# A change to a kernel

A Trainium2 kernel in raw Bass. Each change is traced through the code before it is run; then its result is given, and at the end why.

## The inputs

From the reference program:

~~~python
kernel_name = 'mk_recurrent_d1_jaxref_r8_94d95e'
~~~

The reference program's inputs, by name, type and shape:

~~~text
L0_attn_x: float32 [4, 512, 256]
L0_attn_Wq: float32 [256, 2048]
L0_attn_Wk: float32 [256, 512]
L0_attn_Wv: float32 [256, 512]
L0_attn_Wo: float32 [2048, 256]
L0_ffn_gate_w: float32 [16, 256]
L0_ffn_w_gate_up: float32 [16, 256, 352]
L0_ffn_w_down: float32 [16, 176, 256]
L0_ffn_shared_gate_up: float32 [256, 704]
L0_ffn_shared_down: float32 [352, 256]
~~~

## The kernel

This version passes the check below. Parts that the changes do not touch are left out, as marked.

~~~python
from contextlib import ExitStack
import concourse.bass as bass
from concourse import mybir
F32 = mybir.dt.float32
F16 = mybir.dt.float16
BF16 = mybir.dt.bfloat16
U32 = mybir.dt.uint32
ACT = mybir.ActivationFunctionType
ALU = mybir.AluOpType
AX = mybir.AxisListType
P = 128
B, S, D = 4, 512, 256
KC = D // P
TOK = B * S
NT = TOK // P
QT = S // P
NH, NKV, DH = 16, 4, 128
GH = NH // NKV
NG = B * NKV
E_ROUTED, INTER, TOP_K = 16, 176, 2
E_SHARED = 2
HC = INTER // 2
GU = 2 * INTER
WG, WD = KC * GU, 2 * D
WE = WG + WD
R_TILES = (TOP_K * TOK + E_ROUTED * (P - 1)) // P
R_TILES = -(-R_TILES // 4) * 4
# ... lines 28 to 32 left out
STEPS = SH_STEPS + R_TILES
FILLS = 4
GROUP = 4
BACK = 2
GROUPS = NT // BACK
EARLY = 4
# ... lines 39 to 43 left out
PT_UNIT_COLS = [(0, 512), (512, 512), (1024, 256)]
# ... lines 45 to 56 left out
class Round:
    def __init__(self, i, kind):
        self.i, self.first, self.last = i, kind == "first", kind == "last"
        self.prologue = kind == "prologue"
        self.second, self.third = kind == "second", kind == "third"
# ... lines 62 to 75 left out
    def head(self, j):
        return self.i * GH + j
# ... lines 78 to 82 left out
PROLOGUE, EPILOGUE = Round(-1, "prologue"), Round(NG, "epilogue")
ATTENTION_ITEMS = EPILOGUE.base + len(ITEMS_EPILOGUE)
class Step:
    def __init__(self, n, like, enters):
# ... lines 87 to 92 left out
        first = STEPS - BACK * EARLY
# ... lines 94 to 113 left out
def build(nc, x, wq, wk, wv, wo, gate_t, w_gate_up, w_down, shared_gu, shared_down, rope, ident, mask, iota, tri, rows, digits, out):
    with ExitStack() as ctx:
        def sb(name, shape, dt):
            return ctx.enter_context(nc.sbuf_tensor(name, shape, dt))
        def sem(name):
            return ctx.enter_context(nc.semaphore(name))
# ... lines 120 to 125 left out
        iota_f = sb("iota_f", [P, R_TILES], F32)
        digit = sb("digit", [1, R_TILES], F32)
        tab = sb("tab", [P, 4, S], F32)
        s_sb = sb("s_sb", [P, NT * D], F32)
        row_id = sb("row_id", [P, TOP_K * NT + R_TILES // FILLS], F32)
# ... lines 131 to 144 left out
        topi = sb("topi", [P, NT, 8], U32)
        topf = sb("topf", [P, NT, 2], F32)
        sel = [sb(f"sel{n}", [P, NT, E_ROUTED], F32) for n in range(TOP_K)]
        sel_b = sb("sel_b", [P, NT * E_ROUTED], BF16)
        prob = sb("prob", [P, NT, E_ROUTED], F32)
# ... lines 150 to 161 stand in the diff
        slot_to = sb("slot_to", [P, NT, TOP_K], F32)
        tags = sb("tags", [P, NT, TOP_K, 2], F32)
        tiles = sb("tiles", [P, E_ROUTED], F32)
        tiles_to = sb("tiles_to", [P, E_ROUTED], F32)
        offset = sb("offset", [P, E_ROUTED], F32)
        slot = logit
        tile_e = sb("tile_e", [1, R_TILES], F32)
        group_e = sb("group_e", [1, R_TILES // GROUP], F32)
        group_u = sb("group_u", [1, R_TILES // GROUP], U32)
        meta = sb("meta", [P, R_TILES, 2], F32)
        row_u = sb("row_u", [P, R_TILES], U32)
        NSTG, SCOLS = 6, 1024
        stage = sb("stage", [P, NSTG * SCOLS], F32)
        ERING = 5
        shared_s = [sb("shared_hi", [P, E_SHARED * WE], F16), sb("shared_lo", [P, E_SHARED * WE], BF16)]
        ARENA = 102400
        arena = sb("arena", [P, ARENA // 4], F32)
        taken = [0]
        def carve(cols, dt):
            size = 4 if dt == F32 else 2
            a = taken[0]
            taken[0] = a + cols * size // 4
            assert taken[0] * 4 <= ARENA
            return arena[:, a:taken[0]] if dt == F32 else arena[:, a:taken[0]].bitcast(dt)
        def split(cols):
            return [carve(cols, F16), carve(cols, BF16)]
        wkv_s, wq_s, wo_s = split(2 * KC * 512), split(KC * 2048), split(NH * D)
        qT, kT, v_s = split(GH * S), split(S), split(S)
        rot_a = [carve(S, F32) for _ in range(3)]
        rot_b = [carve(S, F32) for _ in range(3)]
        probs = [carve(PCOLS, F32) for _ in range(2)]
# ... lines 193 to 198 stand in the diff
        ys = carve(4 * D, F32).rearrange("p (r d) -> p r d", r=4)
        sg = carve(2 * INTER, F32).rearrange("p (r n) -> p r n", r=2)
        hid = carve(2 * INTER, F32).rearrange("p (r n) -> p r n", r=2)
        hT = [w[0:HC, :].rearrange("p (r n) -> p r n", r=4) for w in split(4 * 2 * P)]
        AHEAD = 2
        assert 4 * taken[0] + AHEAD * 2 * WE <= 2 * 2 * (2 * KC * 512 + KC * 2048)
        expert_at = arena[:, taken[0]:]
        expert_s = split(E_ROUTED * WE)
# ... lines 207 to 210 left out
        x_back = stage[:, 0:NT * D].rearrange("p (t d) -> p t d", d=D)
        back = expert_at[:, 0:NT * TOP_K * D].rearrange("p (t k d) -> p t k d", t=NT, k=TOP_K)
        xs_dram = nc.dram_tensor("xs_dram", (R_TILES * P, DX), F32).ap()
        ys_dram = nc.dram_tensor("ys_dram", ((TOP_K * NT + R_TILES) * P, D), F32).ap()
# ... lines 215 to 217 left out
        xnT_bank = bank[6:8]
        x_in, ident_in, const_in, tab_in, gate_in = [sem("x_in0"), sem("x_in1"), sem("x_in2")], sem("ident_in"), sem("const_in"), sem("tab_in"), sem("gate_in")
        stage_in = [sem(f"stage_in{n}") for n in range(NSTG)]
        const_cast, zeroed, filled, fill_out, mask_zero = sem("const_cast"), sem("zeroed"), sem("filled"), sem("fill_out"), sem("mask_zero")
# ... lines 222 to 228 stand in the diff
        pt_ps, pt_hi, pt_lo = sem("pt_ps"), sem("pt_hi"), sem("pt_lo")
        pv, o_hi, o_lo = sem("pv"), sem("o_hi"), sem("o_lo")
        misc_ps, misc_free = sem("misc_ps"), sem("misc_free")
        rot_add, rot_hi, rot_lo, v_hi = sem("rot_add"), sem("rot_hi"), sem("rot_lo"), sem("v_hi")
        shared_in, shared_hi, shared_w = sem("shared_in"), sem("shared_hi"), sem("shared_w")
        expert_in = [sem(f"expert_in{n}") for n in range(ERING)]
        expert_hi, even_lo, odd_lo = sem("expert_hi"), sem("even_lo"), sem("odd_lo")
        xs_in = [sem(f"xs_in{n}") for n in range(4)]
        ys_out = [sem(f"ys_out{n}") for n in range(4)]
        xT_ps, xT_hi, xT_lo, ys_ready = sem("xT_ps"), sem("xT_hi"), sem("xT_lo"), sem("ys_ready")
        gu_ps, silued, hidden, hT_ps, hT_hi, hT_lo, down_ps, y_done = (
            sem("gu_ps"), sem("silued"), sem("hidden"), sem("hT_ps"), sem("hT_hi"), sem("hT_lo"), sem("down_ps"), sem("y_done"))
        back_in = [sem(f"back_in{n}") for n in range(GROUPS)]
        x_again = sem("x_again")
        pair_sum, ffn_sum, gate_act, gated, summed, stored = sem("pair_sum"), sem("ffn_sum"), sem("gate_act"), sem("gated"), sem("summed"), sem("stored")
# ... lines 244 to 247 left out
        def w_split(n):
            name = W_CHUNKS[n]
            dst = {"k": wkv_s, "v": wkv_s, "q": wq_s, "o": wo_s}[name[0]]
            at = {"k": 0, "v": 1}[name] if len(name) == 1 else int(name[1])
            return [t[:, at * SCOLS:(at + 1) * SCOLS] for t in dst]
        def w_stage(n):
            return stage[:, n % NSTG * SCOLS:(n % NSTG + 1) * SCOLS]
        LN_TILES = (slice(0, QT), slice(QT, 2 * QT), slice(2 * QT, NT))
        FILL_TILES = R_TILES // FILLS
        SCATTERED = 16 * TOP_K * NT
# ... lines 258 to 263 stand in the diff
                ins = engine.tensor_tensor(expert_s[1][rows_, at + a:at + b], stage[rows_, st + a:st + b],
                                           expert_s[0][rows_, at + a:at + b], ALU.subtract)
            return ins
        block = ctx.enter_context(nc.Block())
        @block.sync
        def _(sp):
            x_t, x_at = x.rearrange("b (t p) d -> p (b t) d", p=P), x_sb.rearrange("p (t d) -> p t d", d=D)
            def load_weights(n):
                name = W_CHUNKS[n]
                if name[0] == "o":
                    host = wo[int(name[1]) * GH * DH:(int(name[1]) + 1) * GH * DH, :].rearrange("(h p) n -> p h n", p=P)
                else:
                    host = {"k": wk, "v": wv, "q": wq}[name[0]].rearrange("(c p) n -> p c n", p=P)
                    if name[0] == "q":
                        host = host[:, :, int(name[1]) * GH * DH:(int(name[1]) + 1) * GH * DH]
                if n >= NSTG:
                    sp.wait_ge(w_lo, n - NSTG + 1)
                sp.dma_start(w_stage(n).rearrange("p (c n) -> p c n", n=host.shape[2]), host).then_inc(stage_in[n % NSTG], 16)
            def load_x(g):
                sp.dma_start(x_at[:, LN_TILES[g]], x_t[:, LN_TILES[g]]).then_inc(x_in[g], 16)
            load_x(0)
            sp.dma_start(ident_f[:], ident).then_inc(ident_in, 16)
# ... lines 286 to 288 left out
            sp.dma_start(tab[:], rope.rearrange("a p s -> p a s")).then_inc(tab_in, 16)
            for n in range(2, W_FIRST):
                load_weights(n)
            for dst, host in ((mask_f, mask), (tri_f, tri), (iota_f[:], iota), (row_id[:], rows), (digit[:], digits)):
                sp.dma_start(dst, host).then_inc(const_in, 16)
# ... lines 294 to 296 left out
            sp.wait_ge(filled, 1)
            xs_tiles = xs_dram.rearrange("(t p) d -> p t d", p=P)
            for c in range(FILLS):
# ... lines 300 to 314 stand in the diff
                sp.dma_start(stage[:, at:at + WG].rearrange("p (c n) -> p c n", c=KC),
                             w_gate_up[e].rearrange("(c p) n -> p c n", p=P)).then_inc(expert_in[e % ERING], 16)
                sp.dma_start(stage[0:HC, at + WG:at + WE].rearrange("p (c n) -> p c n", c=2),
                             w_down[e].rearrange("(c p) n -> p c n", p=HC)).then_inc(expert_in[e % ERING], 16)
                if e == ERING - 1:
                    sp.wait_ge(scattered, SCATTERED)
                    sp.dma_start(meta[:], xs_tiles[:, :, D:DX]).then_inc(meta_in, 16)
            def load_rows(m, k):
                sp.dma_start(xs[:, k, :], xs_dram[bass.ds(m * P, P), 0:D]).then_inc(xs_in[k], 16)
            sp.wait_ge(gu_ps, 1)
            for m in range(4):
                load_rows(m, m)
            with sp.Fori(1, R_TILES // 4) as r:
                for k in range(4):
                    sp.wait_ge(xT_ps, r * 4 + k - 3)
                    load_rows(r * 4 + k, k)
            sp.wait_ge(even_lo, E_ROUTED // 2)
            sp.wait_ge(odd_lo, E_ROUTED // 2)
            sp.dma_start(x_back, x_t).then_inc(x_again, 16)
            sp.wait_ge(down_ps, ROUTED_END)
            for n in range(4):
                sp.wait_ge(ys_out[n], 16 * (R_TILES // 4))
            ys_t = ys_dram[0:TOP_K * TOK, :].rearrange("(t p k) d -> p t k d", p=P, k=TOP_K)
            for g in range(GROUPS):
                t = slice(g * BACK, (g + 1) * BACK)
                sp.dma_start(back[:, t], ys_t[:, t]).then_inc(back_in[g], 16)
            out_t = out.rearrange("b (t p) d -> p (b t) d", p=P)
            for g in range(GROUPS):
                sp.wait_ge(summed, g + 1)
                t = slice(g * BACK, (g + 1) * BACK)
                sp.dma_start(out_t[:, t], s_sb[:, t.start * D:t.stop * D].rearrange("p (t d) -> p t d", d=D)).then_inc(stored, 16)
            sp.wait_ge(stored, 16 * GROUPS)
        @block.gpsimd
        def _(pool):
# ... lines 349 to 352 left out
            def weights_lo(n):
                hi, lo = w_split(n)
                pool.wait_ge(w_hi, n + 1)
                pool.tensor_tensor(lo, w_stage(n), hi, ALU.subtract).then_inc(w_lo, 1)
            for n in range(3):
                weights_lo(n)
            def rotate_sum(name, item, bufs=ROT_BUF):
                buf = bufs[name]
                pool.wait_ge(misc_free, item)
                pool.tensor_tensor(rot_a[buf], rot_a[buf], rot_b[buf], ALU.add).then_inc(rot_add, 1)
            def rotate_lo(name, count, bufs=ROT_BUF):
# ... lines 364 to 366 left out
                pool.wait_ge(rot_hi, count)
                pool.tensor_tensor(dst, rot_a[buf], hi, ALU.subtract).then_inc(rot_lo, 1)
            def divide(h, par):
                pool.wait_ge(inverted, h + 1)
                for qt in range(QT):
                    pr = probs[par][:, P_AT[qt]:P_AT[qt] + (qt + 1) * P]
                    ins = pool.tensor_tensor(pr, pr, rinv[:, par, qt:qt + 1].to_broadcast([P, (qt + 1) * P]), ALU.mult)
# ... lines 374 to 438 left out
            for g in range(GROUPS):
# ... lines 440 to 442 left out
                pool.tensor_tensor(back[:, t, 0, :], back[:, t, 0, :], back[:, t, 1, :], ALU.add).then_inc(pair_sum, 1)
                pool.wait_ge(y_done, NT + (g + 1) * BACK)
                pool.wait_ge(pair_sum, g + 1)
                pool.tensor_tensor(y, y, back[:, t, 0, :], ALU.add).then_inc(ffn_sum, 1)
        @block.scalar
        def _(act):
            act.dma_start(gate_f[:], gate_t.rearrange("(c p) e -> p c e", p=P)).then_inc(gate_in, 16)
            act.wait_ge(gate_in, 16)
            act.copy(gate_s[0][:], gate_f[:].rearrange("p c e -> p (c e)")).then_inc(const_cast, 1)
# ... lines 452 to 454 left out
            def weights_hi(n):
                act.wait_ge(stage_in[n % NSTG], 16 * (n // NSTG + 1))
                act.copy(w_split(n)[0], w_stage(n)).then_inc(w_hi, 1)
# ... lines 458 to 463 left out
            def xnT_hi_part(b, c, ps):
                act.copy(xnT[0][:, c * TOK + b * S:c * TOK + (b + 1) * S], ps).then_inc(xnT_hi, 1)
# ... lines 466 to 476 left out
            act.copy(ident_b[:], ident_f[:]).then_inc(const_cast, 1)
            weights_hi(2)
            weights_hi(3)
            def rotate_hi(name, count, bufs=ROT_BUF):
                act.wait_ge(rot_add, count)
                dst = kT[0] if name == "k" else qT[0][:, int(name[1]) * S:(int(name[1]) + 1) * S]
                act.copy(dst, rot_a[bufs[name]]).then_inc(rot_hi, 1)
            def value_hi(rd):
                act.wait_ge(misc_ps, rd.item("v"))
                act.copy(v_s[0], misc_bank[rd.bank("v")][:]).then_inc(v_hi, 1)
# ... lines 487 to 495 left out
            def probs_hi(h, j, units):
                for u in units:
                    at, cols = PT_UNIT_COLS[u]
                    act.wait_ge(pt_ps, h * 3 + u + 1)
                    act.copy(pT[j % 2][0][:, at:at + cols], pt_bank[(3 * j + u) % 2][:, 0:cols]).then_inc(pt_hi, 1)
            def set_out(t):
                act.wait_ge(slots_ready, 1)
                if not isinstance(t, int) or t > 0:
                    act.wait_ge(scattered, t * (16 * TOP_K))
                for n in range(TOP_K):
                    act.copy(rows_out[:, n, 0:D], xn[:, bass.ds(t * D, D)])
                act.copy(rows_out[:, :, D:DX], tags[:, bass.ds(t, 1)].rearrange("p o n w -> p (o n) w"))
                act.copy(slot_now[:], slot_to[:, bass.ds(t, 1)].rearrange("p o n -> p (o n)")).then_inc(rows_ready, 1)
            def output_hi(rd, j):
                act.wait_ge(pv, rd.head(j) + 1)
                act.copy(oT[0][:, o_cols(rd, j)], o_bank[:]).then_inc(o_hi, 1)
            rotate_hi("q0", PROLOGUE.rot("q0"))
            act.wait_ge(const_in, 16 * 5)
            act.copy(mask_b[:, S - P:S], mask_f).then_inc(const_cast, 1)
            act.copy(tri_b[:], tri_f).then_inc(const_cast, 1)
# ... lines 516 to 519 left out
            normalise(2)
            rotate_hi("q2", PROLOGUE.rot("q2"), ROT_BUF_PROLOGUE)
            def x_items_hi(rd, slot):
                for name in X_ITEMS[slot]:
# ... lines 524 to 533 stand in the diff
                    if rd.second and j == 1:
                        act.wait_ge(rt_shift, 1)
                        act.activation(prob[:], prob[:], ACT.Exp).then_inc(rt_exp, 1)
# ... lines 537 to 544 stand in the diff
                        value_hi(rd)
                        probs_hi(rd.head(j), j, (2,))
                        if rd.tile() is not None:
                            set_out(rd.tile())
                    else:
                        probs_hi(rd.head(j), j, (0, 1))
                        exponentials(h, par)
                        if not rd.last:
                            rotate_hi(f"q{j - 1}", rd.rot(f"q{j - 1}"))
                        probs_hi(rd.head(j), j, (2,))
                    if rd.first:
                        x_items_hi(rd, j)
                        if j == 0:
# ... lines 558 to 565 stand in the diff
                if not rd.last:
                    rotate_hi("k", rd.rot("k"))
                probs_hi(rd.head(3), 3, (0, 1))
                output_hi(rd, 2)
                if rd.last:
                    set_out(NT - 2)
                else:
                    exponentials(rd.head(GH), 0)
                    rotate_hi("q2", rd.rot("q2"))
                probs_hi(rd.head(3), 3, (2,))
            round_(Round(0, "first"))
            round_(Round(1, "second"))
# ... lines 578 to 581 left out
            round_(Round(NG - 1, "last"))
            output_hi(EPILOGUE, -1)
            def expert_hi_part(e):
                act.wait_ge(expert_in[e % ERING], 32 * (e // ERING + 1))
                if e == AHEAD:
                    act.wait_ge(misc_free, ATTENTION_ITEMS)
                at, st = e * WE, e % ERING * WE
                act.copy(expert_s[0][:, at:at + WG], stage[:, st:st + WG])
                act.copy(expert_s[0][0:HC, at + WG:at + WE], stage[0:HC, st + WG:st + WE]).then_inc(expert_hi, 1)
# ... lines 591 to 593 left out
            def step(st):
# ... lines 595 to 605 left out
                if st.t:
                    act.wait_ge(hT_ps, n)
                    act.copy(hT[0][:, st.ring(4, 1), :], hT_bank[st.ring(2, 1)][0:HC, 0:2 * P]).then_inc(hT_hi, 1)
                if st.rows:
                    act.wait_ge(xT_ps, st.tile(-2) + 1)
                    act.copy(xT[st.ring(2)][0], xT_bank[st.ring(2)][:, 0:KC * P]).then_inc(xT_hi, 1)
                if st.like == SH_FIRST - 2:
                    act.wait_ge(meta_in, 16)
                    act.copy(row_u[:], meta[:, :, 1]).then_inc(rows_known, 1)
# ... lines 615 to 629 left out
        def _(dve):
            chain = [0]
            def then(ins):
                chain[0] += 1
                ins.then_inc(rt, 1)
                dve.wait_ge(rt, chain[0])
            dve.wait_ge(const_cast, 1)
            dve.tensor_tensor(gate_s[1][:], gate_f[:].rearrange("p c e -> p (c e)"), gate_s[0][:], ALU.subtract).then_inc(gate_lo, 1)
            def variances(g):
# ... lines 639 to 646 left out
                dve.tensor_scalar(var[:, LN_TILES[g]], mv[:, LN_TILES[g], 1], EPS, None, ALU.add).then_inc(var_ready, 1)
# ... lines 648 to 655 left out
            def normalise(b):
                for t in range(b * QT, (b + 1) * QT):
                    ins = dve.tensor_scalar(xn_t[:, t, :], x_sb[:, t * D:(t + 1) * D], mv[:, t, 0:1], rstd[:, t:t + 1],
                                            ALU.subtract, ALU.mult)
                ins.then_inc(xn_first, 1)
            def shifts(g):
                t = LN_TILES[g]
                then(dve.tensor_tensor(shift[:, t], mv[:, t, 0], rstd[:, t], ALU.mult))
                dve.tensor_scalar(shift[:, t], shift[:, t], -1.0, None, ALU.mult).then_inc(scaled, 1)
            def xnT_lo_part(b, c, ps):
                at = c * TOK + b * S
                dve.wait_ge(xnT_hi, b * KC + c + 1)
                return dve.tensor_tensor(xnT[1][:, at:at + S], ps, xnT[0][:, at:at + S], ALU.subtract)
# ... lines 669 to 680 left out
            def over_e(ap):
                return ap.rearrange("p (t o) -> p t o", o=1).to_broadcast(TE)
            def over_t(ap):
                return ap.rearrange("p (o e) -> p o e", o=1).to_broadcast(TE)
            def route(part):
                if part == 0:
                    for t in range(NT):
                        ins = dve.max(top[:, t, :], logit[:, t, :])
                    then(ins)
                    dve.tensor_tensor(prob[:], logit[:], top[:, :, 0:1].to_broadcast(TE), ALU.subtract).then_inc(rt_shift, 1)
                if part == 1:
# ... lines 692 to 708 stand in the diff
                        dve.tensor_copy(tags[:, :, n, 1], row_id[:, n * NT:(n + 1) * NT])
            def place(rd, part):
                if part == 0:
                    rank_bank = misc_bank[rd.bank("rank")]
                    dve.wait_ge(misc_ps, rd.item("rank"))
                    ranks = rank_bank[:, 0:NT * E_ROUTED].rearrange("p (t e) -> p t e", e=E_ROUTED)
                    counts = rank_bank[:, NT * E_ROUTED:2 * NT * E_ROUTED].rearrange("p (t e) -> p e t", e=E_ROUTED)
                    then(dve.tensor_copy(count, counts))
                    flat = count.rearrange("p e t -> p (e t)")
                    then(dve.tensor_tensor_scan(total[:].rearrange("p e t -> p (e t)"), flat, flat, 0.0, ALU.add, ALU.max))
                    then(dve.tensor_tensor(count, total[:], count, ALU.subtract))
                    dve.tensor_tensor(slot[:], ranks, count.rearrange("p e t -> p t e"), ALU.add).then_inc(misc_free, 1)
                if part == 1:
                    dve.wait_ge(misc_free, rd.base)
                    dve.memset(ends[:, 0:1], 0.0)
                    dve.tensor_scalar(steps128[:], iota_f[:, 0:E_ROUTED], float(P), None, ALU.mult)
                    then(dve.tensor_copy(ends[:, 1:E_ROUTED + 1], total[:, :, NT - 1]))
                    then(dve.tensor_tensor(held[:], ends[:, 1:E_ROUTED + 1], ends[:, 0:E_ROUTED], ALU.subtract))
                    EM = [P, E_ROUTED, E_ROUTED]
                    over = compare[:, 0:E_ROUTED * E_ROUTED].rearrange("p (e m) -> p e m", m=E_ROUTED)
                    then(dve.tensor_tensor(over, held[:].rearrange("p (e o) -> p e o", o=1).to_broadcast(EM),
                                           steps128[:].rearrange("p (o m) -> p o m", o=1).to_broadcast(EM), ALU.is_gt))
                    then(dve.tensor_reduce(tiles[:], over, AX.X, ALU.add))
                    then(dve.tensor_tensor_scan(tiles_to[:], tiles[:], tiles[:], 0.0, ALU.add, ALU.max))
                    then(dve.tensor_tensor(offset[:], tiles_to[:], tiles[:], ALU.subtract))
                if part == 2:
                    then(dve.scalar_tensor_tensor(out=offset[:], in0=offset[:], scalar=float(P), in1=ends[:, 0:E_ROUTED],
                                                  op0=ALU.mult, op1=ALU.subtract))
                    then(dve.tensor_tensor(slot[:], slot[:], over_t(offset[:]), ALU.add))
                    for n in range(TOP_K):
                        ins = dve.tensor_tensor(pick[n][:], sel[n][:], slot[:], ALU.mult)
# ... lines 740 to 756 stand in the diff
                dve.wait_ge(misc_ps, item)
                if freed is not None:
                    dve.wait_ge(rot_lo, freed)
                dve.tensor_tensor(rot_a[buf], ps[:], tab[:, cos, :], ALU.mult)
                half = DH // 2
                if inverted_head is not None:
                    invert_sums(*inverted_head)
                dve.tensor_tensor(rot_b[buf][0:half, :], ps[half:DH, :], tab[half:DH, sin, :], ALU.mult)
                dve.tensor_tensor(rot_b[buf][half:DH, :], ps[0:half, :], tab[0:half, sin, :], ALU.mult).then_inc(misc_free, 1)
            def value_lo(rd):
                dve.wait_ge(v_hi, rd.i + 1)
                dve.tensor_tensor(v_s[1], misc_bank[rd.bank("v")][:], v_s[0], ALU.subtract).then_inc(misc_free, 1)
            def row_max(h, par, units=(0, 1, 2)):
                for u in units:
                    unit = SCORE_UNITS[u]
                    dve.wait_ge(scores, h * 3 + u + 1)
                    dve.tensor_tensor(waited[:, par, u:u + 1], one[:], one[:], ALU.mult)
                    for qt, col in unit:
                        n = (qt + 1) * P
                        ins = dve.tensor_tensor_reduce(score_bank[u][:, col:col + n], score_bank[u][:, col:col + n], mask_b[:, S - n:S],
                                                       -1.0, 3e38, ALU.add, ALU.min, nmax[:, par, qt:qt + 1])
                    ins.then_inc(maxed, 1)
            def invert_sums(h, par):
                dve.wait_ge(exped, h * 3 + 3)
                dve.reciprocal(rinv[:, par, :], rsum[:, par, :]).then_inc(inverted, 1)
            def probs_lo(h, j, units):
                for u in units:
                    at, cols = PT_UNIT_COLS[u]
                    dve.wait_ge(pt_hi, h * 3 + u + 1)
                    dve.tensor_tensor(pT[j % 2][1][:, at:at + cols], pt_bank[(3 * j + u) % 2][:, 0:cols], pT[j % 2][0][:, at:at + cols],
                                      ALU.subtract).then_inc(pt_lo, 1)
            def output_lo(rd, j):
                dve.wait_ge(o_hi, rd.head(j) + 1)
                cols = o_cols(rd, j)
                dve.tensor_tensor(oT[1][:, cols], o_bank[:], oT[0][:, cols], ALU.subtract).then_inc(o_lo, 1)
            def add_projection(rd, q):
                at = ((rd.i - 1) // NKV) * (QT * D) + q * D
                dve.wait_ge(misc_ps, rd.item(f"o{q}"))
                dve.wait_ge(misc_free, rd.item(f"o{q}") - 4)
                dve.tensor_tensor(s_sb[:, bass.ds(at, D)], misc_bank[rd.bank(f"o{q}")][:, 0:D], s_sb[:, bass.ds(at, D)],
                                  ALU.add).then_inc(misc_free, 1)
            def first_rope(name, freed=None, inverted_head=None):
                rotate_products(name, PROLOGUE.item(name), PROLOGUE.bank(name), freed, inverted_head, ROT_BUF_PROLOGUE)
            dve.wait_ge(tab_in, 16)
            first_rope("q0")
# ... lines 802 to 808 stand in the diff
            invert_roots(2)
            shifts(2)
            first_rope("q2", PROLOGUE.rot("k"), (0, 0))
            first_rope("q3", PROLOGUE.rot("q1"))
            def logits(rd):
                item = rd.item("logit")
                dve.wait_ge(misc_ps, item)
                dve.tensor_copy(logit[:], misc_bank[rd.bank("logit")][:, 0:NT * E_ROUTED].rearrange("p (t e) -> p t e", e=E_ROUTED)).then_inc(misc_free, 1)
                dve.wait_ge(const_in, 16 * 5)
# ... lines 818 to 827 stand in the diff
                if rd.first:
                    freed["q0"], freed["k"] = PROLOGUE.rot("q0"), PROLOGUE.rot("q2")
                def rope(name, inverted_head=None):
                    if not rd.last:
                        rotate_products(name, rd.item(name), rd.bank(name), freed[name], inverted_head)
                    elif inverted_head is not None:
                        invert_sums(*inverted_head)
                for j in range(GH - 1):
                    h, par = rd.head(j + 1), (j + 1) % 2
                    if j == 2:
# ... lines 838 to 845 stand in the diff
                    else:
                        probs_lo(rd.head(j), j, (0, 1))
                        rope(("q0", "q1", "k")[j], (h, par))
                        if not rd.first:
                            add_projection(rd, j - 1)
                    probs_lo(rd.head(j), j, (2,))
                    if rd.first:
                        x_items_lo(rd, j)
                    if rd.second:
                        if j < 2:
                            route(j + 1)
# ... lines 857 to 871 stand in the diff
                output_lo(rd, 2)
                rope("q3", None if rd.last else (rd.head(GH), 0))
                probs_lo(rd.head(3), 3, (2,))
                if rd.first:
                    logits(rd)
# ... lines 877 to 882 stand in the diff
            round_(Round(2, "third"))
            with dve.Fori(3, NG - 1) as i:
                round_(Round(i, "loop"))
            round_(Round(NG - 1, "last"))
            output_lo(EPILOGUE, -1)
            for q in range(QT):
                add_projection(EPILOGUE, q)
            def finish(g):
                cols = slice(g * BACK * D, (g + 1) * BACK * D)
# ... lines 892 to 895 left out
                dve.tensor_tensor(s_sb[:, cols], s_sb[:, cols], y_sb[:, cols], ALU.mult).then_inc(gated, 1)
                dve.wait_ge(gated, g + 1)
                s = s_sb[:, cols].rearrange("p (t d) -> p t d", d=D)
                dve.tensor_tensor(s, s, x_back[:, g * BACK:(g + 1) * BACK, :], ALU.add).then_inc(summed, 1)
            def step(st):
                n = st.n
                if st.gu:
                    dve.wait_ge(silued, n + 1)
                    dve.tensor_tensor(hid[:, st.ring(2), :], gu_bank[st.ring(2)][:, INTER:GU], sg[:, st.ring(2), :], ALU.mult).then_inc(hidden, 1)
                if st.y and not st.routed(LAG):
# ... lines 906 to 913 left out
                    else:
                        dve.wait_ge(y_done, d - NT + 1)
                        dve.tensor_tensor(yt, yt, ps, ALU.add).then_inc(y_done, 1)
                if st.t:
                    dve.wait_ge(hT_hi, n)
                    dve.tensor_tensor(hT[1][:, st.ring(4, 1), :], hT_bank[st.ring(2, 1)][0:HC, 0:2 * P], hT[0][:, st.ring(4, 1), :],
                                      ALU.subtract).then_inc(hT_lo, 1)
                if st.rows:
                    dve.wait_ge(xT_hi, st.tile(-2) + 1)
                    dve.tensor_tensor(xT[st.ring(2)][1], xT_bank[st.ring(2)][:, 0:KC * P], xT[st.ring(2)][0], ALU.subtract).then_inc(xT_lo, 1)
# ... lines 924 to 933 left out
        def _(pe):
# ... lines 935 to 962 left out
            def rank(rd):
                pe.wait_ge(chosen, 1)
# ... lines 965 to 998 left out
            def score(h, j, queries, keys, reuse):
                pe.wait_ge(rot_lo, queries)
                if keys is not None:
# ... lines 1002 to 1011 left out
            def transpose_probs(h, j, units, first):
                for u in units:
                    if u == 0:
                        pe.wait_ge(normed, h + 1)
                    if not first or j > 0 or u == 2:
# ... lines 1017 to 1022 left out
            def weigh_values(rd, j):
                h = rd.head(j)
                if j == 0:
                    pe.wait_ge(misc_free, rd.item("v"))
                if j > 0 or not rd.first:
                    pe.wait_ge(o_lo, h)
# ... lines 1029 to 1031 left out
                        pe.wait_ge(pt_lo, h * 3 + kt + 1)
                    for n, (a, m) in enumerate(PASSES):
                        ins = pe.matmul(o_bank[:, kt * P:S], v_s[a][:, kt * DH:(kt + 1) * DH], pT[j % 2][m][:, PT_AT[kt]:PT_AT[kt] + n_q],
                                        start=(kt == 0 and n == 0), stop=(kt == 2 and n == 2))
# ... lines 1036 to 1046 stand in the diff
                ins.then_inc(misc_ps, 1)
            pe.wait_ge(w_lo, 2)
            pe.wait_ge(xnT_lo, KC)
            project(PROLOGUE, "q0")
# ... lines 1051 to 1053 left out
            pe.wait_ge(const_cast, 4)
            score(0, 0, PROLOGUE.rot("q0"), PROLOGUE.rot("k"), False)
            project(PROLOGUE, "q3")
            def round_(rd):
                queries = [rd.i * 5 + n for n in (1, PROLOGUE.rot("q1") if rd.first else 2, 4, 5)]
                for j in range(GH - 1):
                    h = rd.head(j)
                    score(h + 1, j + 1, queries[j + 1], None, True)
                    if j == 0:
                        if not rd.last:
                            project(rd, "q0")
                        transpose_probs(h, j, (0, 1), rd.first)
                        if not rd.first:
                            weigh_values(rd, -1)
                        project_values(rd)
                        transpose_probs(h, j, (2,), rd.first)
                    else:
                        transpose_probs(h, j, (0, 1), rd.first)
                        if not rd.last:
                            project(rd, ("q0", "q1", "k")[j])
                        if not rd.first:
                            project_out(rd, j - 1)
                        transpose_probs(h, j, (2,), rd.first)
                        weigh_values(rd, j - 1)
                        if rd.second and j == 2:
                            rank(rd)
                    if rd.first:
# ... lines 1081 to 1121 left out
            def step(st):
                n = st.n
                if st.ring(GROUP) == 0:
                    before = experts[1]
                    load_experts(st, 1)
                if st.gu:
                    gu = gu_bank[st.ring(2)][:, 0:GU]
                    if st.like == 0:
                        pe.wait_ge(shared_w, 2)
# ... lines 1131 to 1146 left out
                if st.ring(GROUP) == 0:
                    experts[0] = before
                    load_experts(st, 0)
                if st.y:
# ... lines 1151 to 1154 left out
                    for c in range(2):
                        for p, (a, b) in enumerate(PASSES):
                            ins = pe.matmul(y_bank[st.ring(2, LAG)][:, 0:D], hT[a][:, st.ring(4, LAG), c * P:(c + 1) * P],
                                            w[b][0:HC, WG + c * D:WG + (c + 1) * D],
                                            start=(c == 0 and p == 0), stop=(c == 1 and p == 2))
                    ins.then_inc(down_ps, 1)
                if st.t:
# ... lines 1162 to 1164 left out
                    for c in range(2):
                        ins = pe.transpose(hT_bank[st.ring(2, 1)][0:HC, c * P:(c + 1) * P], hid[:, st.ring(2, 1), c * HC:(c + 1) * HC], ident_f[:])
                    ins.then_inc(hT_ps, 1)
                if st.rows:
                    m = st.tile(-2)
                    if st.like + 2 == SH_FIRST:
                        pe.wait_ge(misc_free, ATTENTION_ITEMS)
                    pe.wait_ge(xs_in[st.ring(4, -2)], (m - st.ring(4, -2)) * 4 + 16)
                    if st.like + 2 >= SH_FIRST + 2:
                        pe.wait_ge(xT_lo, m - 1)
# ... lines 1175 to 1181 stand in the diff
    import concourse.bacc as bacc
    from concourse.bass_utils import run_bass_kernel_spmd
    pos = np.arange(S, dtype=np.float32)
    half = DH // 2
    inv_freq = (1.0 / 10000.0 ** (np.arange(half, dtype=np.float32) / np.float32(half))).astype(np.float32)
# ... lines 1187 to 1190 left out
    xs = np.stack([np.repeat(scale[:, None], half, 1), np.repeat(1.0 / scale[:, None], half, 1)], -1).reshape(S, DH)
    sgn = np.concatenate([-np.ones(half), np.ones(half)])
    qs, ks = xs / np.sqrt(DH), 1.0 / xs
    tables = [cos * qs, np.roll(sin * sgn * qs, -half, 1), cos * ks, np.roll(sin * sgn * ks, -half, 1)]
# ... lines 1195 to 1197 left out
    empty = TOP_K * TOK + np.arange(R_TILES // FILLS)[None] * P + np.arange(P)[:, None]
    rows = np.concatenate([rows, empty], 1).astype(np.float32)
    arrays = {
# ... lines 1201 to 1205 left out
        "iota": np.tile(np.arange(R_TILES, dtype=np.float32), (P, 1)), "tri": np.triu(np.ones((P, P), np.float32), 1),
        "rows": rows, "digits": (float(E_ROUTED) ** (np.arange(R_TILES) % GROUP)).astype(np.float32)[None],
# ... lines 1208 to 1214 left out
~~~

## The check

Each version is built for the chip and then run in the instruction-level simulator with its race detector on. The run must end, and the outputs must be finite and agree with the reference within bounds. A version can fail by a data race, a semaphore race, a deadlock, NaN or inf, wrong values, a read of memory that it has not written, or a refusal by the build. The simulator fills memory that was never written with NaN and refuses most reads of bytes that still belong to an earlier tile.

## Change 1, to the kernel above

~~~diff
--- before.py
+++ after.py
@@ -150,12 +150,12 @@
         pick = [sb(f"pick{n}", [P, NT, E_ROUTED], F32) for n in range(TOP_K)]
         zsum = sb("zsum", [P, NT], F32)
         weight = sb("weight", [P, NT], F32)
-        count = prob[:].rearrange("p t e -> p (t e)").rearrange("p (e t) -> p e t", t=NT)
         total = sb("total", [P, E_ROUTED, NT], F32)
         ends = sb("ends", [P, E_ROUTED + 1], F32)
         held = sb("held", [P, E_ROUTED], F32)
         steps128 = sb("steps128", [P, E_ROUTED], F32)
         compare = sb("compare", [P, R_TILES * E_ROUTED], F32)
+        count = compare[:, E_ROUTED * E_ROUTED:E_ROUTED * (E_ROUTED + NT)].rearrange("p (e t) -> p e t", t=NT)
         mask_f, tri_f = compare[:, 0:P], compare[:, P:2 * P]
         rows_out = compare[:, 0:TOP_K * DX].rearrange("p (n d) -> p n d", d=DX)
         slot_now = sb("slot_now", [P, TOP_K], U32)
@@ -193,6 +193,7 @@
         pT = [split(PCOLS) for _ in range(2)]
         x_sb = arena[:, taken[0]:taken[0] + NT * D]
         oT = split(2 * GH * S)
+        before = arena[0:1, 0:R_TILES * E_ROUTED].rearrange("p (i e) -> p i e", e=E_ROUTED)
         taken[0] = 0
         xT = [split(KC * P) for _ in range(2)]
         xs = carve(4 * D, F32).rearrange("p (r d) -> p r d", r=4)
@@ -222,7 +223,8 @@
         w_hi, w_lo = sem("w_hi"), sem("w_lo")
         var_ready, rooted = sem("var_ready"), sem("rooted")
         gate_lo, scaled, xn_first, xn_last, xnT_ps, xnT_hi, xnT_lo = sem("gate_lo"), sem("scaled"), sem("xn_first"), sem("xn_last"), sem("xnT_ps"), sem("xnT_hi"), sem("xnT_lo")
-        rt, rt_shift, rt_exp, chosen, slots_ready = sem("rt"), sem("rt_shift"), sem("rt_exp"), sem("chosen"), sem("slots_ready")
+        rt, rt_shift, rt_exp, rt_sum, picked, chosen = sem("rt"), sem("rt_shift"), sem("rt_exp"), sem("rt_sum"), sem("picked"), sem("chosen")
+        slots_ready, tiles_ready = sem("slots_ready"), sem("tiles_ready")
         rows_ready, scattered, rows_known = sem("rows_ready"), sem("scattered"), sem("rows_known")
         meta_in = sem("meta_in")
         scores, maxed, exped, inverted, normed = sem("scores"), sem("maxed"), sem("exped"), sem("inverted"), sem("normed")
@@ -258,6 +260,9 @@
         fill = s_sb[:, 0:FILL_TILES * DX].rearrange("p (t d) -> p t d", d=DX)
         def o_cols(rd, j):
             return bass.ds(((rd.i + (j < 0)) % 2) * (GH * S) + j % GH * S, S)
+        def shared_parts(half):
+            to, at = half * WE, (ERING - E_SHARED + half) * WE
+            return [(rows_, slice(to + a, to + b), slice(at + a, at + b)) for rows_, a, b in ((slice(0, P), 0, WG), (slice(0, HC), WG, WE))]
         def expert_lo(engine, e):
             at, st = e * WE, e % ERING * WE
             for rows_, a, b in ((slice(0, P), 0, WG), (slice(0, HC), WG, WE)):
@@ -300,15 +305,16 @@
                 sp.dma_start(xs_tiles[:, c * FILL_TILES:(c + 1) * FILL_TILES], fill).then_inc(fill_out, 16)
             sp.wait_ge(w_lo, N_CHUNKS)
             for half in range(E_SHARED):
-                at = half * WE
+                at = (ERING - E_SHARED + half) * WE
                 for c in range(KC):
                     sp.dma_start(stage[:, at + c * GU:at + (c + 1) * GU].rearrange("p (w n) -> p w n", w=2),
                                  shared_gu[c * P:(c + 1) * P, :].rearrange("p (w n) -> p w n", w=2)[:, :, half * INTER:(half + 1) * INTER]
                                  ).then_inc(shared_in, 16)
                 sp.dma_start(stage[0:HC, at + WG:at + WE].rearrange("p (c n) -> p c n", c=2),
                              shared_down[half * INTER:(half + 1) * INTER, :].rearrange("(c p) n -> p c n", p=HC)).then_inc(shared_in, 16)
-            sp.wait_ge(shared_w, 2)
             for e in range(E_ROUTED):
+                if e == ERING - E_SHARED:
+                    sp.wait_ge(shared_w, 2)
                 if e >= ERING:
                     sp.wait_ge(odd_lo if (e - ERING) % 2 else even_lo, (e - ERING) // 2 + 1)
                 at = e % ERING * WE
@@ -524,10 +530,9 @@
                     x_item_hi(rd, name)
             def shared_hi_part(half):
                 act.wait_ge(shared_in, 16 * (KC + 1) * E_SHARED)
-                a, b = half * WE, half * WE + WG
-                act.copy(shared_s[0][:, a:b], stage[:, a:b])
-                a, b = b, (half + 1) * WE
-                act.copy(shared_s[0][0:HC, a:b], stage[0:HC, a:b]).then_inc(shared_hi, 1)
+                for rows_, to, at in shared_parts(half):
+                    ins = act.copy(shared_s[0][rows_, to], stage[rows_, at])
+                ins.then_inc(shared_hi, 1)
             def round_(rd):
                 for j in range(GH - 1):
                     h, par = rd.head(j + 1), (j + 1) % 2
@@ -537,8 +542,11 @@
                     if j == 2:
                         output_hi(rd, 0)
                     if j == 0:
+                        if rd.first:
+                            probs_hi(rd.head(j), j, (0, 1))
                         exponentials(h, par)
-                        probs_hi(rd.head(j), j, (0, 1))
+                        if not rd.first:
+                            probs_hi(rd.head(j), j, (0, 1))
                         rotate_hi("q3", rd.i * 5 + 5)
                         if not rd.first:
                             output_hi(rd, -1)
@@ -558,8 +566,8 @@
                             normalise(3)
                     if rd.early and j < 2:
                         weights_hi(W_FIRST + 2 * rd.i + j)
-                    if rd.last and j < E_SHARED:
-                        shared_hi_part(j)
+                    if rd.last and j > 0:
+                        shared_hi_part(j - 1)
                 output_hi(rd, 1)
                 if rd.first:
                     x_items_hi(rd, GH - 1)
@@ -692,17 +700,21 @@
                     for t in range(NT):
                         ins = dve.max_index(topi[:, t, :], top[:, t, :], logit[:, t, :])
                     then(ins)
-                    then(dve.tensor_copy(topf[:], topi[:, :, 0:2]))
+                    dve.tensor_copy(topf[:], topi[:, :, 0:2]).then_inc(picked, 1)
+                if part == 2:
+                    dve.wait_ge(picked, 1)
                     for n in range(TOP_K):
                         ins = dve.tensor_tensor(sel[n][:], over_t(iota_f[:, 0:E_ROUTED]), topf[:, :, n:n + 1].to_broadcast(TE), ALU.is_equal)
                     then(ins)
                     dve.tensor_tensor(sel_b[:].rearrange("p (t e) -> p t e", e=E_ROUTED), sel[0][:], sel[1][:], ALU.add).then_inc(chosen, 1)
-                if part == 2:
+                if part == 3:
                     dve.wait_ge(rt_exp, 1)
                     for n in range(TOP_K):
                         dve.tensor_tensor(pick[n][:], sel[n][:], prob[:], ALU.mult)
                     then(dve.tensor_reduce(zsum[:], prob[:], AX.X, ALU.add))
-                    then(dve.reciprocal(zsum[:], zsum[:]))
+                    dve.reciprocal(zsum[:], zsum[:]).then_inc(rt_sum, 1)
+                if part == 4:
+                    dve.wait_ge(rt_sum, 1)
                     for n in range(TOP_K):
                         then(dve.tensor_reduce(weight[:], pick[n][:], AX.X, ALU.add))
                         then(dve.tensor_tensor(tags[:, :, n, 0], weight[:], zsum[:], ALU.mult))
@@ -740,17 +752,16 @@
                     then(ins)
                     for n in range(TOP_K):
                         ins = dve.tensor_reduce(slot_to[:, :, n], pick[n][:], AX.X, ALU.add)
-                    then(ins)
-                if part == 3:
-                    IE = [1, R_TILES, E_ROUTED]
-                    before = compare[0:1, :].rearrange("p (i e) -> p i e", e=E_ROUTED)
-                    then(dve.tensor_tensor(before, tiles_to[0:1, :].rearrange("p (o e) -> p o e", o=1).to_broadcast(IE),
-                                           iota_f[0:1, :].rearrange("p (i o) -> p i o", o=1).to_broadcast(IE), ALU.is_le))
-                    then(dve.tensor_reduce(tile_e[:], before, AX.X, ALU.add))
-                    then(dve.tensor_scalar(tile_e[:], tile_e[:], float(E_ROUTED - 1), None, ALU.min))
-                    then(dve.tensor_tensor(tile_e[:], tile_e[:], digit[:], ALU.mult))
-                    then(dve.tensor_reduce(group_e[:], tile_e[:].rearrange("p (i k) -> p i k", k=GROUP), AX.X, ALU.add))
-                    dve.tensor_copy(group_u[:], group_e[:]).then_inc(slots_ready, 1)
+                    ins.then_inc(slots_ready, 1)
+            def tile_experts():
+                IE = [1, R_TILES, E_ROUTED]
+                then(dve.tensor_tensor(before, tiles_to[0:1, :].rearrange("p (o e) -> p o e", o=1).to_broadcast(IE),
+                                       iota_f[0:1, :].rearrange("p (i o) -> p i o", o=1).to_broadcast(IE), ALU.is_le))
+                then(dve.tensor_reduce(tile_e[:], before, AX.X, ALU.add))
+                then(dve.tensor_scalar(tile_e[:], tile_e[:], float(E_ROUTED - 1), None, ALU.min))
+                then(dve.tensor_tensor(tile_e[:], tile_e[:], digit[:], ALU.mult))
+                then(dve.tensor_reduce(group_e[:], tile_e[:].rearrange("p (i k) -> p i k", k=GROUP), AX.X, ALU.add))
+                dve.tensor_copy(group_u[:], group_e[:]).then_inc(tiles_ready, 1)
             def rotate_products(name, item, bank_n, freed, inverted_head=None, bufs=ROT_BUF):
                 ps, buf = misc_bank[bank_n], bufs[name]
                 cos, sin = (2, 3) if name == "k" else (0, 1)
@@ -802,7 +813,7 @@
             first_rope("k")
             first_rope("q1")
             variances(2)
-            dve.wait_ge(const_cast, 3)
+            dve.wait_ge(const_cast, 4)
             dve.wait_ge(mask_zero, 1)
             dve.wait_ge(zeroed, 2)
             row_max(0, 0)
@@ -818,10 +829,9 @@
                 dve.wait_ge(misc_free, item)
             def shared_lo(half):
                 dve.wait_ge(shared_hi, half + 1)
-                a, b = half * WE, half * WE + WG
-                dve.tensor_tensor(shared_s[1][:, a:b], stage[:, a:b], shared_s[0][:, a:b], ALU.subtract)
-                a, b = b, (half + 1) * WE
-                dve.tensor_tensor(shared_s[1][0:HC, a:b], stage[0:HC, a:b], shared_s[0][0:HC, a:b], ALU.subtract).then_inc(shared_w, 1)
+                for rows_, to, at in shared_parts(half):
+                    ins = dve.tensor_tensor(shared_s[1][rows_, to], stage[rows_, at], shared_s[0][rows_, to], ALU.subtract)
+                ins.then_inc(shared_w, 1)
             def round_(rd):
                 i = rd.i
                 freed = {"q0": i * 5 + 4, "q1": i * 5 + 5, "k": i * 5 + 3, "q2": i * 5 + 6, "q3": i * 5 + 7}
@@ -838,8 +848,11 @@
                         output_lo(rd, 0)
                     row_max(h, par)
                     if j == 0:
+                        if rd.first:
+                            probs_lo(rd.head(j), j, (0, 1))
                         rope("q0", (h, par))
-                        probs_lo(rd.head(j), j, (0, 1))
+                        if not rd.first:
+                            probs_lo(rd.head(j), j, (0, 1))
                         if not rd.first:
                             output_lo(rd, -1)
                         value_lo(rd)
@@ -857,15 +870,18 @@
                         else:
                             place(rd, 0)
                     if rd.third:
-                        place(rd, j + 1)
-                    if rd.last and j < E_SHARED:
-                        shared_lo(j)
+                        if j == 0:
+                            route(4)
+                        else:
+                            place(rd, j)
                 output_lo(rd, 1)
                 rope("q2")
                 if rd.first:
                     x_items_lo(rd, GH - 1)
                 else:
                     add_projection(rd, 2)
+                if rd.last:
+                    shared_lo(0)
                 probs_lo(rd.head(3), 3, (0, 1))
                 if not rd.last:
                     row_max(rd.head(GH), 0)
@@ -877,6 +893,11 @@
                     route(0)
                 else:
                     add_projection(rd, 3)
+                if rd.second:
+                    route(3)
+                if rd.last:
+                    shared_lo(1)
+                    tile_experts()
             round_(Round(0, "first"))
             dve.wait_ge(zeroed, 4)
             round_(Round(1, "second"))
@@ -1036,11 +1057,13 @@
                 ins.then_inc(pv, 1)
             def project_out(rd, q):
                 i, item, ps = rd.i - 1, rd.item(f"o{q}"), misc_bank[rd.bank(f"o{q}")]
-                pe.wait_ge(o_lo, rd.i * GH)
+                pe.wait_ge(o_lo, rd.i * GH - 1 if rd is EPILOGUE else rd.i * GH)
                 pe.wait_ge(misc_free, item - 2)
                 heads = [t[:, bass.ds((i % 2) * (GH * S), GH * S)] for t in oT]
                 w = [t[:, bass.ds((i % NKV) * (GH * D), GH * D)] for t in wo_s]
                 for j in range(GH):
+                    if rd is EPILOGUE and j == GH - 1:
+                        pe.wait_ge(o_lo, rd.i * GH)
                     for n, (a, m) in enumerate(PASSES):
                         ins = pe.matmul(ps[:, 0:D], heads[a][:, j * S + q * P:j * S + (q + 1) * P], w[m][:, j * D:(j + 1) * D],
                                         start=(j == 0 and n == 0), stop=(j == GH - 1 and n == 2))
@@ -1175,7 +1198,7 @@
                     for c in range(KC):
                         ins = pe.transpose(xT_bank[st.ring(2)][:, c * P:(c + 1) * P], xs[:, st.ring(4, -2), c * P:(c + 1) * P], ident_f[:])
                     ins.then_inc(xT_ps, 1)
-            pe.wait_ge(slots_ready, 1)
+            pe.wait_ge(tiles_ready, 1)
             ffn_steps(pe, step)
 def kernel(**inputs):
     import numpy as np
~~~

### Trace

1. The diff, hunk by hunk.
 - `count` moves from `prob` to `compare[:, 256:512]`.
 - `before` moves from `compare[0:1, :]` to `arena[0:1, 0:768]`.
 - Semaphores `rt_sum`, `picked` and `tiles_ready` are new.
 - `shared_parts` is added, and shared weights stage at `(ERING - E_SHARED + half) * WE`.
 - SP: `shared_w` wait moves from before the expert loop to e == 3.
 - ACT: `shared_hi_part` uses the parts and runs at j = 1, 2 of the last round; in the first round `probs_hi` precedes `exponentials` at j = 0.
 - DVE: `route` goes from parts 0..2 to 0..4, with 3 ending the second round and 4 opening the third; `place` parts 1 and 2 run at j = 1, 2; old part 3 becomes `tile_experts` at the end of the last round; `const_cast` 4 replaces 3; `shared_lo` moves; first-round `probs_lo` precedes `rope`.
 - PE: the epilogue `project_out` waits for `o_lo` 63, then 64 before j = 3; `tiles_ready` replaces `slots_ready` before the steps.

2. Sizes. R_TILES = (4096 + 2032) // 128 = 47, rounded to 48. `compare` has 48 * 16 = 768 columns. `count` takes 256 to 512, that is 16 * 16 elements. WG = 704, WD = 512, WE = 1216. Five ring slots end at 6080, inside the 6144 columns of `stage`. No SBUF tensor grows.

3. Does `count` collide in `compare`? `mask_f` and `tri_f` occupy 0:256, and `over` occupies 0:256. `rows_out` starts at 0 and, as it holds two rows wider than D, crosses 256. `count` is last read by `dve.tensor_tensor(slot[:], ranks, count..., ALU.add).then_inc(misc_free, 1)` in the second round. ACT writes `rows_out` only after `act.wait_ge(slots_ready, 1)`, which the third round's last `slot_to` reduction gives, after `dve.wait_ge(misc_free, rd.base)` and many `then` waits. The order closes. `before` no longer touches `compare`, so `rows_out` may be live during `tile_experts`.

4. `prob` now lives longer. `rt_shift` comes from `route(0)`, ACT exponentiates at j = 1 of the second round, and `route(3)` waits for `rt_exp` at the round's end. Between them `place(rd, 0)` writes `count` and `slot`, which is `logit`. Could it overwrite `logit` before the subtraction into `prob` has read it? `route(1)`, j = 0, issues `max_index` afterwards, and its `then(ins)` waits for that later instruction in DVE's strict FIFO. ACT's exp reads `prob`, not `logit`. Nothing else printed writes `prob`, so no conflict remains.

5. Route parts in sequence. j = 0: `topf` copy gives `picked` 1. j = 1: `dve.wait_ge(picked, 1)`, the two `sel` writes, `then(ins)`, then `chosen`. PE's `rank` waits for `chosen` at j = 2 of that round; DVE's j = 1 work does not need `rank`, so there is no cycle. `place(0)` at j = 2 waits for `misc_ps` of the rank item. Part 3 writes `pick`, reduces `prob` under `then`, and takes the reciprocal into `rt_sum`. Part 4 waits for it, then reads `pick` and `zsum`. The `pick` writes precede the awaited reduction on the same queue. `place(2)` rewrites `pick` later, after those reads were awaited through `then`. `tags` is finished before later `then` waits and hence before `slots_ready`. This closes.

6. `place` parts in the third round: j = 0 gives `route(4)`, j = 1 part 1, j = 2 part 2 with `slots_ready`. The old part 3 also set `slots_ready` at j = 2, so ACT's `set_out` meets it no later in the round than before. Its increment sits on the second reduction; the first precedes it on the queue. The dropped `then(ins)` increments neither `rt` nor `chain`, so the counts still match. The Fori body has no `rt` increment, so `tile_experts` continues a static count.

7. `before` in the arena. `wkv_s` hi starts at arena 0: 2048 F16 columns are 1024 words. So 0:768 of partition 0 is K/V weight data. Is it dead? The last round calls `project(rd, ...)` only when `not rd.last`, but `project_values` at j = 0 always runs. ACT's `value_hi` waits for its `misc_ps`, and DVE's `value_lo` waits for `v_hi` at j = 0. PE's earlier K projections precede that matmul in order. `tile_experts` comes at the end of that round, so the weights have been read. The earlier subtraction reads by Pool were finished before PE could use the low parts.

8. The other side: the second layout puts `xT` at 0:512 and `xs` at 512:1536, both overlapping 0:768. SP writes `xs` after `sp.wait_ge(gu_ps, 1)`; `gu_ps` comes from PE's step, and PE first does `pe.wait_ge(tiles_ready, 1)`. `tiles_ready` is on the final copy, after `before` was reduced under `then`. ACT writes `xT` after `xT_ps`, also behind that wait. `expert_s` begins at 512 + 1024 + 1024 + 704 + 704 + 1024 = 4992, so early expert writes miss it. `tiles_to`, `digit` and `iota_f` were written before. The local `before` in PE's `step` is a separate name. `group_u` is read by PE's expert selection, behind `tiles_ready`; `load_experts` itself is left out.

9. Shared staging. The halves occupy 3648:4864 and 4864:6080. SP has waited for all `w_lo`, so old chunks are read. Experts 0, 1, 2 fill 0:3648, disjoint. Expert 3 waits for `shared_w` 2, given by both `shared_lo` calls; each waited for ACT's read through `shared_hi`. `shared_hi` waits for 16 * 3 * 2 = 96, exactly six DMAs. ACT does the halves at j = 1 and 2, DVE after those, and neither needs expert 3: no cycle. Each `expert_in` sum of 32 is full for its two DMAs. Destination columns `half * WE` agree with before. Lines 207 to 210 are left out.

10. First-round reorder. Does `pt_ps` of head 0, units 0 and 1, need `exped` of head 1? PE does `score(1)`, `project(rd, "q0")`, then the transposes, with `normed` 1 from head 0, whose sums were inverted in the prologue by `first_rope("q2", ..., (0, 0))`. For units 0 and 1 the guard `not first or j > 0 or u == 2` skips the bank wait. So ACT's `probs_hi` can proceed, then `exponentials(1)`. DVE has done `row_max(1)` first, so `maxed` is available; its `probs_lo` then needs only `pt_hi`. The `rope` wait for `exped` 6 follows. PE's unit 2 gets `pt_lo` earlier, not later. Pool's order is left out, but the passing ACT order already made `pt_ps` of head 0 precede `rotate_hi("q3")`. No cycle appears.

11. `const_cast` 4: increments shown are `gate_s`, `ident_b`, `mask_b`, `tri_b`; ACT reaches the fourth after `const_in` 80, without needing DVE's `row_max(0)`. PE also waits for 4. This only strengthens ordering.

12. Epilogue projection: 16 * 4 - 1 = 63 completes heads 0 to 62, so j = 0..2 of group 15 are ready; 64 comes from `output_lo(EPILOGUE, -1)` for j = 3. The wait inside the accumulation precedes the matmuls that read that head; `start` and `stop` are unchanged. DVE's `output_lo` follows `shared_lo(1)` and `tile_experts`, neither of which waits on the epilogue.

13. Forecast: no fault was found. The riskiest access is DVE's write of `before` over `wkv_s` and under `xT`/`xs`; `value_lo`'s wait on `v_hi` closes the past side and `pe.wait_ge(tiles_ready, 1)` the future side. Remaining doubt lies in omitted Pool lines and lines 207 to 210. The version should pass.

Verdict before the run: it passes the check (chance of passing: 88 in 100).

### Result

The version passed the check.

## Why change 1 passed

A near version failed with a data race:

~~~text
RaceCondition: Single-core race (core 0)
WRITE(arena) without proper synchronization with prior op READ(arena) which is DVE instruction #1480, but this WRITE is only synchronized with DVE instructions through #1475.
Prior Instruction I-2881 : DVE TensorReduce wait:S[rt]>=43 out=[dt.float32@tile_e_set:[[48, 1], [1, 48]]] in=[dt.float32@arena_set+13312:[[25600, 1], [16, 48], [1, 16]]] op=AluOpType.add axis=AxisListType.X  update:S[rt]++1
Current Instruction I-541 :  PL TensorTensor wait:S[expert_hi]>=1 out=[dt.bfloat16@arena_set+28032:[[51200, 128], [1, 704]]] in=[dt.float32@stage_set:[[6144, 128], [1, 704]], dt.float16@arena_set+8576:[[51200, 128], [1, 704]]] op=AluOpType.subtract 
~~~

From that version to this one:

~~~diff
--- before.py
+++ after.py
@@ -188,5 +188,4 @@
         wkv_s, wq_s, wo_s = split(2 * KC * 512), split(KC * 2048), split(NH * D)
         qT, kT, v_s = split(GH * S), split(S), split(S)
-        before = arena[0:1, taken[0]:taken[0] + R_TILES * E_ROUTED].rearrange("p (i e) -> p i e", e=E_ROUTED)
         rot_a = [carve(S, F32) for _ in range(3)]
         rot_b = [carve(S, F32) for _ in range(3)]
@@ -195,4 +194,5 @@
         x_sb = arena[:, taken[0]:taken[0] + NT * D]
         oT = split(2 * GH * S)
+        before = arena[0:1, 0:R_TILES * E_ROUTED].rearrange("p (i e) -> p i e", e=E_ROUTED)
         taken[0] = 0
         xT = [split(KC * P) for _ in range(2)]
~~~

The easiest place to break is the new scratch `before`, which `tile_experts` writes and reduces late in the last round, when expert loading may already be running.

The near version put it at `taken[0]` after `v_s`. Recounted in 4-byte words, 2048 + 4096 + 4096 + 2048 + 512 + 512 = 13312, the message's `arena_set+13312`, so `before` spanned 13312:14080. `expert_s[1]` starts at 14016 (the message's 28032 in 2-byte elements), so 64 words on partition 0 overlap. The message names both sides: DVE's `tile_e` reduction reads, and Pool's expert subtraction writes after only `S[expert_hi]>=1`. Nothing there waits for the reduction.

This version puts `before` at `arena[0:1, 0:R_TILES * E_ROUTED]`, words 0:768. Expert weights begin at 4288, so they miss it. The later tenants `xT` and `xs` do overlap, but `pe.wait_ge(tiles_ready, 1)` precedes every `xT_ps` and `gu_ps`, on which their writers wait. The earlier tenant `wkv_s` is dead: `value_lo` waits for `v_hi`, behind the last `project_values`.

The rule, that a write must be ordered after an earlier read of the same bytes, comes from the message.

On a chip. No chip run of this version is shown, and a pass in the simulator leaves that open.

The trace in hindsight. The forecast was right, and steps 7 and 8 decided it: they close the past and future tenants of words 0:768.

Step 8 is false in "512 + 1024 + 1024 + 704 + 704 + 1024 = 4992". `sg` and `hid` are each `2 * INTER` = 352 F32 words, so the sum is 512 + 1024 + 1024 + 352 + 352 + 1024 = 4288, which the message confirms (8576 in 2-byte elements). The finding stands, since 768 is below 4288.

Step 8 left `load_experts` unseen, step 9 lines 207 to 210, and step 10 Pool's order. The pass settles these doubts for the simulator's check; other schedules were not run.

To carry over. When scratch is laid over an arena with two lifetimes, add up the word ranges of both layouts and, for each overlapping tenant of the later one, find the wait that holds its writer until the scratch's last read.
